# Ordering across the phase boundaries of the fused AdaLN and mixture-of-experts kernel: row-store semaphores, the hand-over from shared expert to routed slots, and the token-position matmuls

A Trainium2 kernel in raw Bass, reviewed for correctness before it was run.

## The reference

~~~python
import numpy as np
import jax
import jax.numpy as jnp
def _softmax(x, axis=-1):
    return jax.nn.softmax(x, axis=axis)
def _gelu(x):
    return jax.nn.gelu(x, approximate=True)
def _silu(x):
    return jax.nn.silu(x)
def _sigmoid(x):
    return jax.nn.sigmoid(x)
def _layernorm(x, axis=-1, eps=1e-05):
    m = jnp.mean(x, axis=axis, keepdims=True)
    v = jnp.var(x, axis=axis, keepdims=True)
    return (x - m) / jnp.sqrt(v + eps)
def _scatter_add(tgt, idx, src, axis=0):
    return tgt.at[idx].add(src)
def _segment_sum(src, seg, n):
    return jax.ops.segment_sum(src, seg, n)
kernel_name = 'mk_adaln_ffn_d1_seqx_r8_8c658a'
def setup_inputs(seed: int=0):
    np.random.seed(seed)
    _w = jnp.asarray
    def _rec_inputs():
        import jax
        import jax.numpy as jnp
        _rk = jax.random.key(seed)
        x = 7.22e-05 + 1 * jax.random.normal(jax.random.fold_in(_rk, 1), (8, 128, 512), jnp.float32)
        _lenS = 128 - jax.random.randint(jax.random.fold_in(_rk, 7), (8,), 0, max(1, 128 // 4) + 1, jnp.int32)
        _lenS2 = 128 - jax.random.randint(jax.random.fold_in(_rk, 8), (8,), 0, max(1, 128 // 4) + 1, jnp.int32)
        condB_coeff = 0.00219231 + 0.0100837 * jax.random.normal(jax.random.fold_in(_rk, 11), (8,), jnp.float32)
        _validS = jnp.arange(128)[None, :] < _lenS[:, None]
        _validS2 = jnp.arange(128)[None, :] < _lenS2[:, None]
        _causal = jnp.tril(jnp.ones((128, 128), dtype=bool))
        mask_Bx4096x4096_ik1 = jnp.where(jnp.ones((8, 512, 512), dtype=bool), 1, 0).astype(jnp.int32)
        return (x, condB_coeff, mask_Bx4096x4096_ik1)
    x, condB_coeff, mask_Bx4096x4096_ik1 = _rec_inputs()
    def _L0_cond_setup():
        import jax, jax.numpy as jnp
        import numpy as np
        B, S, D_IN, D_OUT = (4, 64, 512, 512)
        key = jax.random.key(seed)
        k1, k2, k3, k4, k5 = jax.random.split(key, 5)
        hidden_states = jax.random.normal(k1, (B, S, D_IN), dtype=jnp.float32)
        W = jax.random.normal(k2, (D_OUT, D_IN), dtype=jnp.float32) * 0.02
        b = jax.random.normal(k3, (D_OUT,), dtype=jnp.float32) * 0.02
        coeff = jax.random.normal(k4, (B,), dtype=jnp.float32) * 0.01
        mask = jax.random.randint(k5, (B, D_IN, D_OUT), 0, 2, dtype=jnp.int32)
        return {'hidden_states': hidden_states, 'W': W, 'b': b, 'coeff': coeff, 'mask': mask}
    _L0_cond_all = _L0_cond_setup()
    _L0_cond_in = {k: v for k, v in _L0_cond_all.items() if k in ('W', 'b')}
    del _L0_cond_all
    def _L0_ffn_setup():
        import jax, jax.numpy as jnp
        import numpy as np
        H = 512
        I = 256
        E = 16
        TOPK = 4
        SI = 256
        key = jax.random.key(seed)
        ks = jax.random.split(key, 9)
        s = 0.02
        return {'hidden_states': jax.random.normal(ks[0], (2, 256, H), dtype=jnp.float32), 'gate_w': jax.random.normal(ks[1], (E, H), dtype=jnp.float32) * s, 'bias': jnp.zeros((E,), dtype=jnp.float32), 'Wg': jax.random.normal(ks[2], (E, I, H), dtype=jnp.float32) * s, 'Wu': jax.random.normal(ks[3], (E, I, H), dtype=jnp.float32) * s, 'Wd': jax.random.normal(ks[4], (E, H, I), dtype=jnp.float32) * s, 'Sg': jax.random.normal(ks[5], (SI, H), dtype=jnp.float32) * s, 'Su': jax.random.normal(ks[6], (SI, H), dtype=jnp.float32) * s, 'Sd': jax.random.normal(ks[7], (H, SI), dtype=jnp.float32) * s}
    _L0_ffn_all = _L0_ffn_setup()
    _L0_ffn_in = {k: v for k, v in _L0_ffn_all.items() if k in ('gate_w', 'bias', 'Wg', 'Wu', 'Wd', 'Sg', 'Su', 'Sd')}
    del _L0_ffn_all
    return {'x': x, 'condB_coeff': condB_coeff, 'mask_Bx4096x4096_ik1': mask_Bx4096x4096_ik1, 'L0_cond_W': _L0_cond_in['W'], 'L0_cond_b': _L0_cond_in['b'], 'L0_ffn_gate_w': _L0_ffn_in['gate_w'], 'L0_ffn_bias': _L0_ffn_in['bias'], 'L0_ffn_Wg': _L0_ffn_in['Wg'], 'L0_ffn_Wu': _L0_ffn_in['Wu'], 'L0_ffn_Wd': _L0_ffn_in['Wd'], 'L0_ffn_Sg': _L0_ffn_in['Sg'], 'L0_ffn_Su': _L0_ffn_in['Su'], 'L0_ffn_Sd': _L0_ffn_in['Sd']}
def reference(x, condB_coeff, mask_Bx4096x4096_ik1, L0_cond_W, L0_cond_b, L0_ffn_gate_w, L0_ffn_bias, L0_ffn_Wg, L0_ffn_Wu, L0_ffn_Wd, L0_ffn_Sg, L0_ffn_Su, L0_ffn_Sd):
    import jax
    import jax.numpy as jnp
    def _L0_cond_ref(hidden_states, W, b, coeff, mask):
        import jax, jax.numpy as jnp
        import numpy as np
        B, S, D_IN, D_OUT = (4, 64, 512, 512)
        output = jnp.einsum('bsi,oi->bso', hidden_states, W) + b
        sign = (2 * mask - 1).astype(hidden_states.dtype)
        diff = jnp.einsum('bsi,bio->bso', hidden_states, sign)
        return output + diff * coeff[:, None, None]
    def _L0_ffn_ref(hidden_states, gate_w, bias, Wg, Wu, Wd, Sg, Su, Sd):
        import jax, jax.numpy as jnp
        import numpy as np
        H = 512
        I = 256
        E = 16
        TOPK = 4
        SI = 256
        orig_shape = hidden_states.shape
        x = hidden_states.reshape(-1, orig_shape[-1])
        scores = jax.nn.sigmoid(x @ gate_w.T) + bias
        topk_w, topk_idx = jax.lax.top_k(scores, TOPK)
        topk_w = topk_w / (jnp.sum(topk_w, axis=-1, keepdims=True) + 1e-20)
        cw = jnp.sum(jax.nn.one_hot(topk_idx, E, dtype=x.dtype) * topk_w[..., None], axis=1)
        g = jnp.einsum('th,eih->eti', x, Wg)
        u = jnp.einsum('th,eih->eti', x, Wu)
        z = jax.nn.silu(g) * u
        zw = z * cw.T[:, :, None]
        out = jnp.einsum('eti,ehi->th', zw, Wd)
        out = out + jax.nn.silu(x @ Sg.T) * (x @ Su.T) @ Sd.T
        return out.reshape(orig_shape)
    x = x + _L0_ffn_ref(_L0_cond_ref(x, L0_cond_W, L0_cond_b, condB_coeff, mask_Bx4096x4096_ik1), L0_ffn_gate_w, L0_ffn_bias, L0_ffn_Wg, L0_ffn_Wu, L0_ffn_Wd, L0_ffn_Sg, L0_ffn_Su, L0_ffn_Sd)
    return x
_drawn_inputs = setup_inputs
def setup_inputs(seed=0):
    import zlib
    import numpy as np
    out = dict(_drawn_inputs(seed))
    spreads = {'L0_ffn_bias': (0.0, 0.8)}
    factors = {'condB_coeff': 6.352,
     'L0_cond_W': 4.691,
     'L0_cond_b': 8.0,
     'L0_ffn_gate_w': 8.0,
     'L0_ffn_Wg': 8.0,
     'L0_ffn_Wu': 8.0,
     'L0_ffn_Wd': 8.0,
     'L0_ffn_Sg': 4.187,
     'L0_ffn_Su': 4.095,
     'L0_ffn_Sd': 4.143}
    for name, (base, spread) in spreads.items():
        noise = np.random.default_rng([zlib.crc32(name.encode()), seed]).standard_normal(out[name].shape)
        drawn = base * np.exp(spread * noise) if base else spread * noise
        out[name] = jnp.asarray(drawn.astype(out[name].dtype))
    for name, factor in factors.items():
        out[name] = (out[name] * factor).astype(out[name].dtype)
    return out
~~~

## The kernel before

This version failed with a semaphore race:

~~~text
SemaphoreRace: DVE (I-11576) waits for semaphore $110 hst >= 96, which can be met by SP (I-105) (incremented it to 96) and also by SP (I-107) (incremented it to 112): on hardware the wait may pass after either.
~~~

Parts that the change does not touch are left out, as marked.

~~~python
from contextlib import ExitStack
import concourse.bass as bass
from concourse import mybir
F32 = mybir.dt.float32
F32R = mybir.dt.float32r
BF16 = mybir.dt.bfloat16
I32 = mybir.dt.int32
U32 = mybir.dt.uint32
ALU = mybir.AluOpType
ACT = mybir.ActivationFunctionType
AX_X = mybir.AxisListType.X
P = 128
LOG_P = 7
TOPK = 4
WORD_BITS = 24
MARK = 64
def const_layout(E, n_slots):
    return {
        "ident": P, "before": P, "ones": P, "column": P, "slot": n_slots, "power": n_slots,
        "expert": E, "upto": E * E, "below": E * E, "run": E + 2, "token1": 1, "trash": 1,
    }
def adaln_ffn(nc, xT, x, coeff, mask, WT, bias_cond, gateT, bias_gate, WguT, WdT, SguT, SdT, consts, out):
    n_tiles = xT.shape[0]
    H = x.shape[2]
    KH = H // P
    E = gateT.shape[2]
    KI = WdT.shape[2]
    I = KI * P
    NT = n_tiles * P
    ROW = H + E
    MIN_SLOTS = TOPK * n_tiles
    MAX_SLOTS = MIN_SLOTS + E - 1
    NS = 2 * WORD_BITS
    assert MAX_SLOTS <= NS
    SH = n_tiles
    with ExitStack() as ctx:
        def sb(name, shape, dt=F32):
            return ctx.enter_context(nc.sbuf_tensor(name, shape, dt))
        def bank(name):
            return ctx.enter_context(nc.psum_tensor(name, [P, 512], F32))
        def sem(name):
            return ctx.enter_context(nc.semaphore(name))
        h_rows = nc.dram_tensor("h_rows", [NT, ROW], F32, kind="Internal").ap()
        sums = nc.dram_tensor("sums", [NT + P, H], F32, kind="Internal").ap()
# ... lines 45 to 50 left out
        raw_mask = sb("raw_mask", [P, 2, KH * H], I32)
        sign = [sb(f"sign{i}", [P, KH, H], F32R) for i in range(2)]
        raw_xT = [sb(f"raw_xT{i}", [P, KH, P]) for i in range(2)]
        xT_hi = [sb(f"xT_hi{i}", [P, KH, P], F32R) for i in range(2)]
        xT_lo = [sb(f"xT_lo{i}", [P, KH, P], F32R) for i in range(2)]
        h_nat = [sb(f"h_nat{i}", [P, H]) for i in range(2)]
        hT_hi = sb("hT_hi", [P, n_tiles, KH, P], F32R)
        hT_lo = sb("hT_lo", [P, n_tiles, KH, P], F32R)
# ... lines 59 to 64 left out
        zT_lo = [sb(f"zT_lo{i}", [P, KI, P], F32R) for i in range(2)]
        y = h_nat
        layout = const_layout(E, NS)
        k_all = sb("k_all", [P, sum(layout.values())])
        const, at = {}, 0
        for name, width in layout.items():
            const[name] = k_all[:, at:at + width]
            at += width
        before_r = sb("before_r", [P, P], F32R)
        ones_r = sb("ones_r", [P, P], F32R)
        column_b = sb("column_b", [P, P], BF16)
# ... lines 76 to 86 left out
        wk = sb("wk", [P, n_tiles, TOPK])
        cw = sb("cw", [P, n_tiles, E])
        sel = sb("sel", [P, n_tiles, E], F32R)
        sel_all = sb("sel_all", [P, E], F32R)
        pos_i = sb("pos_i", [P, n_tiles * E], I32)
# ... lines 92 to 114 left out
        AV = sb("AV", [P, n_tiles, 2, NS, E], BF16)
# ... lines 116 to 119 left out
        cw_row = sb("cw_row", [P, E])
        cw_col = sb("cw_col", [P, MAX_SLOTS])
        scratch = raw_mask[:].rearrange("p a b -> p (a b)")
        B = [scratch[:, i * NT // 2:(i + 1) * NT // 2].bitcast(BF16).rearrange("p (t c) -> p t c", t=n_tiles)
             for i in range(2)]
        def part(start, *shape):
            n = 1
            for d in shape:
                n *= d
            v = scratch[:, start:start + n].bitcast(F32)
            if len(shape) == 2:
                return v.rearrange("p (a b) -> p a b", a=shape[0])
            return v.rearrange("p (a b c) -> p a b c", a=shape[0], b=shape[1])
        hot = part(0, n_tiles, E, TOPK)
        hotw = part(n_tiles * E * TOPK, n_tiles, E, TOPK)
        ended = part(0, NS, E)
        ended_a = part(NS * E, NS, E)
        begun = part(2 * NS * E, NS, E)
        tri = part(3 * NS * E, E, E)
        at_run = part(3 * NS * E, E + 2, E)
        ps_a = [bank(f"ps_a{i}") for i in range(2)]
        ps_b = [bank(f"ps_b{i}") for i in range(2)]
        ps_t = [bank(f"ps_t{i}") for i in range(2)]
        ps_z = bank("ps_z")
        ps_g = bank("ps_g")
        (s_small, s_wst0, s_wst1, s_whi, s_wlo, s_xhi, s_xlo, s_sign, s_cond, s_h, s_hst, s_hT, s_hThi, s_hTlo,
         s_gate, s_gwhi, s_gwlo, s_sig, s_cw, s_cwst, s_sel, s_pos, s_words, s_dve, s_B, s_list, s_idx,
         s_up, s_silu, s_zmul, s_zT, s_zhi, s_zlo, s_down, s_ysh, s_yex, s_trash,
         s_guhi, s_gulo, s_dhi, s_dlo, s_xgT, s_xghi, s_xglo, s_cwsel, s_scat, s_done, s_out, s_const) = [
            sem(n) for n in (
                "small wst0 wst1 whi wlo xhi xlo sign cond h hst hT hThi hTlo gate gwhi gwlo sig cw cwst sel pos "
                "words dve B list idx up silu zmul zT zhi zlo down ysh yex trash guhi gulo dhi dlo xgT xghi xglo "
                "cwsel scat done out const").split()]
        s_xT = [sem(f"xT{i}") for i in range(2)]
        s_mask = [sem(f"mask{i}") for i in range(2)]
        s_xnat = [sem(f"xnat{i}") for i in range(2)]
        s_yst = [sem(f"yst{i}") for i in range(2)]
        s_raw = [sem(f"raw{i}") for i in range(2)]
        s_gath = [sem(f"gath{i}") for i in range(2)]
        N_SMALL = 5
        lists_after = {m: range(4 * (m - 1), 4 * m) for m in range(1, 5)}
        def slots(eng, body):
            count = [None]
            def step(s):
                def more(then, otherwise):
                    if s + 1 < MIN_SLOTS:
                        then()
                        step(s + 1)
                    elif s + 1 == MAX_SLOTS:
                        otherwise()
                    else:
                        with eng.If(count[0] > s + 1):
                            then()
                            step(s + 1)
                        with eng.Else():
                            otherwise()
                body(s, more)
            eng.wait_ge(s_words, 1)
            count[0] = eng.value_load(words[0:1, 0:1], min_val=MIN_SLOTS, max_val=MAX_SLOTS)
            step(0)
# ... lines 180 to 183 left out
            return (pair[s // WORD_BITS] >> (s % WORD_BITS)) & 1
        block = ctx.enter_context(nc.Block())
        @block.sync
        def _(sp):
            def tile_in(t):
                if t >= 2:
                    sp.wait_ge(s_xhi, t - 1)
                    sp.wait_ge(s_xlo, t - 1)
                    sp.wait_ge(s_sign, t - 1)
                sp.dma_start(raw_xT[t % 2][:], xT[t]).then_inc(s_xT[t % 2], 16)
                sp.dma_start(raw_mask[:, t % 2, :], mask[t].rearrange("p k n -> p (k n)")).then_inc(s_mask[t % 2], 16)
            sp.dma_start(raw_xT[0][:], xT[0]).then_inc(s_xT[0], 16)
            sp.dma_start(raw_gu[0][:], WT).then_inc(s_wst0, 16)
            sp.dma_start(raw_mask[:, 0, :], mask[0].rearrange("p k n -> p (k n)")).then_inc(s_mask[0], 16)
            for dst, src in ((b_cond[:], bias_cond), (c_col[:], coeff), (raw_gate[:], gateT), (b_gate[:], bias_gate),
                             (k_all[:], consts)):
                sp.dma_start(dst, src).then_inc(s_small, 16)
            tile_in(1)
            for t in range(n_tiles):
                if t + 2 < n_tiles:
                    tile_in(t + 2)
                if t == 3:
                    sp.dma_start(raw_gu[1][:], SguT).then_inc(s_wst1, 16)
                    sp.dma_start(raw_d[1][:], SdT).then_inc(s_wst1, 16)
                sp.wait_ge(s_h, 2 * (t + 1))
                sp.dma_start(h_rows[t * P:(t + 1) * P, 0:H], h_nat[t % 2][:]).then_inc(s_hst, 16)
            sp.wait_ge(s_cw, 1)
            sp.dma_start(h_rows.rearrange("(t p) c -> p t c", p=P)[:, :, H:ROW], cw[:]).then_inc(s_cwst, 16)
            def run_in(e1, i):
                sp.dma_start(raw_gu[i][:], WguT[bass.ds(e1 - 1, 1), :, :, :].rearrange("e p k n -> (e p) k n")).then_inc(s_raw[i], 16)
                sp.dma_start(raw_d[i][:], WdT[bass.ds(e1 - 1, 1), :, :, :].rearrange("e p k n -> (e p) k n")).then_inc(s_raw[i], 16)
            sp.wait_ge(s_words, 1)
            sp.wait_ge(s_whi, 2)
            sp.wait_ge(s_wlo, 2)
            for r in range(2):
                run_in(sp.value_load(runs_i[0:1, r:r + 1], min_val=1, max_val=E), r)
            def slot(s, more):
                with sp.If(sp.value_load(first_i[0:1, s:s + 1], min_val=0, max_val=1) > 0):
                    run = sp.value_load(run_i[0:1, s:s + 1], min_val=0, max_val=E - 1)
                    e1 = sp.value_load(runs_i[0:1, bass.ds(run + 2, 1)], min_val=0, max_val=E)
                    with sp.If(e1 > 0):
                        for q in (s_guhi, s_gulo, s_dhi, s_dlo):
                            sp.wait_ge(q, s + 1)
                        known = sp.value_load(runs_i[0:1, bass.ds(run + 2, 1)], min_val=1, max_val=E)
                        with sp.If((run & 1) > 0):
                            run_in(known, 1)
                        with sp.Else():
                            run_in(known, 0)
                more(lambda: None, lambda: None)
            slots(sp, slot)
            sp.wait_ge(s_done, 1)
            sp.dma_start(out.rearrange("t p h -> (t p) h"), sums[0:NT, :]).then_inc(s_out, 16)
            sp.wait_ge(s_out, 16)
        def gather(pool, s):
            if s >= 2:
                pool.wait_ge(s_xgT, s - 1)
                pool.wait_ge(s_cwsel, s - 1)
            pool.indirect_dma_start(xg[s % 2][:], None, h_rows, bass.IndirectOffsetOnAxis(ap=take_i[:, s:s + 1], axis=0))\
                .then_inc(s_gath[s % 2], 16)
        @block.gpsimd
        def _(pool):
            def split_lo(s):
                pool.wait_ge((s_wst0, s_wst1)[s], 16 * (1 + s))
                pool.wait_ge(s_whi, s + 1)
                last = pool.tensor_tensor(gu_lo[:, s], raw_gu[s][:], gu_hi[:, s], ALU.subtract)
                if s:
                    last = pool.tensor_tensor(d_lo[:, s], raw_d[s][:], d_hi[:, s], ALU.subtract)
                last.then_inc(s_wlo, 1)
            split_lo(0)
            for t in range(n_tiles):
                pool.wait_ge(s_mask[t % 2], 16 * (t // 2 + 1))
                if t >= 2:
                    pool.wait_ge(s_cond, t - 1)
                pool.tensor_scalar(sign[t % 2][:], raw_mask[:, t % 2, :], 2, -1, ALU.mult, ALU.add).then_inc(s_sign, 1)
                if t == 5:
                    split_lo(1)
            pool.wait_ge(s_small, 16 * N_SMALL)
            pool.dma_start(sums[NT:NT + P, :], b_cond[:]).then_inc(s_trash, 16)
            def residual_in(m):
                pool.dma_start(x_nat[m % 2], x[m]).then_inc(s_xnat[m % 2], 16)
            pool.wait_ge(s_xhi, n_tiles)
            pool.wait_ge(s_xlo, n_tiles)
            residual_in(0)
            residual_in(1)
            for m in range(SH):
                pool.wait_ge(s_ysh, m + 1)
                pool.dma_start(sums[m * P:(m + 1) * P, :], y[m % 2][:]).then_inc(s_yst[m % 2], 16)
                if m + 2 < SH:
                    residual_in(m + 2)
                if m == SH - 3:
                    pool.wait_ge(s_idx, 1)
                    pool.wait_ge(s_hst, 16 * n_tiles)
                    pool.wait_ge(s_cwst, 16)
                    for s in range(2):
                        gather(pool, s)
            pool.wait_ge(s_trash, 16)
            for i in range(2):
                pool.wait_ge(s_yst[i], 16 * (SH // 2))
            def scatter(s):
                pool.wait_ge(s_yex, s + 1)
                if s:
                    pool.wait_ge(s_scat, 16 * s)
                pool.indirect_dma_start(sums, bass.IndirectOffsetOnAxis(ap=give_i[:, s:s + 1], axis=0), y[s % 2][:], None,
                                        compute_op=ALU.add).then_inc(s_scat, 16)
            def slot(s, more):
                if s >= 2:
                    scatter(s - 2)
                def otherwise():
                    if s:
                        scatter(s - 1)
                    scatter(s)
                    pool.wait_ge(s_scat, 16 * (s + 1))
                    pool.sem_inc(s_done, 1)
                def then():
                    if 2 <= s + 1 < MAX_SLOTS:
                        gather(pool, s + 1)
                more(then, otherwise)
# ... lines 301 to 318 left out
        def _(act):
            def split_hi(s):
                act.wait_ge((s_wst0, s_wst1)[s], 16 * (1 + s))
                last = act.copy(gu_hi[:, s], raw_gu[s][:])
                if s:
                    last = act.copy(d_hi[:, s], raw_d[s][:])
                last.then_inc(s_whi, 1)
            def x_hi(t):
                act.wait_ge(s_xT[t % 2], 16 * (t // 2 + 1))
                if t >= 2:
                    act.wait_ge(s_cond, t - 1)
                act.copy(xT_hi[t % 2][:], raw_xT[t % 2][:]).then_inc(s_xhi, 1)
            x_hi(0)
            split_hi(0)
            act.wait_ge(s_small, 16 * N_SMALL)
            act.copy(gate_hi[:], raw_gate[:]).then_inc(s_gwhi, 1)
            for t in range(n_tiles):
                if t + 1 < n_tiles:
                    x_hi(t + 1)
                act.wait_ge(s_hT, t + 1)
                act.copy(hT_hi[:, t], ps_t[t % 2][:]).then_inc(s_hThi, 1)
                if t == 4:
                    split_hi(1)
            act.wait_ge(s_gate, n_tiles)
            act.activation(scores[:], ps_g[:, 0:n_tiles * E], ACT.Sigmoid).then_inc(s_sig, 1)
            def silu_of(m):
                act.wait_ge(s_up, m + 1)
                if m >= 2:
                    act.wait_ge(s_zT, m - 1)
                act.activation(silu[m % 2][:], ps_a[m % 2][:, 0:I], ACT.Silu).then_inc(s_silu, 1)
            def zT_hi_of(m):
                act.wait_ge(s_zT, m + 1)
                if m >= 2:
                    act.wait_ge(s_down, m - 1)
                act.copy(zT_hi[m % 2][:], ps_z[:, 0:I]).then_inc(s_zhi, 1)
            for m in range(SH):
                silu_of(m)
                if m:
                    zT_hi_of(m - 1)
                if m == 5:
                    act.wait_ge(s_raw[0], 32)
                    act.copy(gu_hi[:, 0], raw_gu[0][:]).then_inc(s_guhi, 1)
                    act.copy(d_hi[:, 0], raw_d[0][:]).then_inc(s_dhi, 1)
            zT_hi_of(SH - 1)
            def row_hi(s):
                act.wait_ge(s_xgT, s + 1)
                act.wait_ge(s_up, SH + s - 1)
                act.copy(xT_hi[s % 2][:], ps_t[s % 2][:]).then_inc(s_xghi, 1)
            def weighted(s):
                act.wait_ge(s_down, SH + s + 1)
                act.wait_ge(s_cwsel, s + 1)
                if s < 2:
                    act.wait_ge(s_yst[s % 2], 16 * (SH // 2))
                else:
                    act.wait_ge(s_scat, 16 * (s - 1))
                act.activation(y[s % 2][:], ps_b[s % 2][:], ACT.Copy, scale=cw_col[:, s:s + 1]).then_inc(s_yex, 1)
            row_hi(0)
            act.wait_ge(s_words, 1)
            word = flag_words(act, 0)
            def slot(s, more):
                if s >= 2:
                    weighted(s - 2)
                if s:
                    split_next(act, word, s - 1, lambda i: act.copy(d_hi[:, i], raw_d[i][:]), s_dhi,
                               (s_silu, SH + s), (s_down, SH + s - 1))
                    zT_hi_of(SH + s - 1)
                def rest():
                    split_next(act, word, s, lambda i: act.copy(gu_hi[:, i], raw_gu[i][:]), s_guhi,
                               (s_silu, SH + s), (s_up, SH + s))
                    silu_of(SH + s)
                def then():
                    row_hi(s + 1)
                    rest()
                def otherwise():
                    silu_of(SH + s)
                    weighted(s - 1)
                    zT_hi_of(SH + s)
                    weighted(s)
                more(then, otherwise)
            slots(act, slot)
        @block.vector
        def _(dve):
            step = [0]
            def link(ins):
                step[0] += 1
                ins.then_inc(s_dve, 1)
            def linked():
                dve.wait_ge(s_dve, step[0])
            def chain(ins):
                link(ins)
                linked()
            dve.wait_ge(s_xT[0], 16)
            def x_lo(t):
                dve.wait_ge(s_xhi, t + 1)
                if t >= 2:
                    dve.wait_ge(s_cond, t - 1)
                dve.tensor_tensor(xT_lo[t % 2][:], raw_xT[t % 2][:], xT_hi[t % 2][:], ALU.subtract).then_inc(s_xlo, 1)
            x_lo(0)
            dve.wait_ge(s_gwhi, 1)
            dve.tensor_tensor(gate_lo[:], raw_gate[:], gate_hi[:], ALU.subtract).then_inc(s_gwlo, 1)
            link(dve.tensor_copy(before_r[:], const["before"]))
            link(dve.tensor_copy(ones_r[:], const["ones"]))
            link(dve.tensor_copy(column_b[:], const["column"]))
            link(dve.tensor_scalar(slot_b[:], const["slot"].unsqueeze(2).broadcast_to([P, NS, E]), float(MARK), None, ALU.add))
            for t in range(n_tiles):
                if t + 1 < n_tiles:
                    x_lo(t + 1)
                dve.wait_ge(s_cond, t + 1)
                dve.wait_ge(s_small, 16 * N_SMALL)
                if t >= 2:
                    dve.wait_ge(s_hT, t - 1)
                    dve.wait_ge(s_hst, 16 * (t - 1))
                dve.scalar_tensor_tensor(h_nat[t % 2][:], ps_b[t % 2][:], c_col[:, t:t + 1], b_cond[:],
                                         ALU.mult, ALU.add).then_inc(s_h, 1)
                dve.wait_ge(s_h, 2 * t + 1)
                dve.tensor_tensor(h_nat[t % 2][:], h_nat[t % 2][:], ps_a[t % 2][:], ALU.add).then_inc(s_h, 1)
                dve.wait_ge(s_hThi, t + 1)
                dve.tensor_tensor(hT_lo[:, t], ps_t[t % 2][:], hT_hi[:, t], ALU.subtract).then_inc(s_hTlo, 1)
            dve.wait_ge(s_sig, 1)
            dve.wait_ge(s_sign, n_tiles)
            chain(dve.tensor_tensor(scores[:], scores[:], b_gate[:].unsqueeze(1).broadcast_to([P, n_tiles, E]), ALU.add))
            for t in range(n_tiles):
                link(dve.max(top8[:, t, :], scores[:, t, :]))
            linked()
            for t in range(n_tiles):
                link(dve.max_index(idx8[:, t, :], top8[:, t, :], scores[:, t, :]))
            link(dve.tensor_reduce(wsum[:], top8[:, :, 0:TOPK], AX_X, ALU.add))
            linked()
            link(dve.tensor_copy(idxf[:], idx8[:]))
            chain(dve.tensor_scalar(winv[:], wsum[:], 1e-20, None, ALU.add))
            for t in range(n_tiles):
                link(dve.tensor_tensor(hot[:, t], idxf[:, t, 0:TOPK].unsqueeze(1).broadcast_to([P, E, TOPK]),
                                       const["expert"].unsqueeze(2).broadcast_to([P, E, TOPK]), ALU.is_equal))
            link(dve.reciprocal(wsum[:], winv[:]))
            linked()
            with nc.allow_low_precision(reason="0 and 1"):
                dve.tensor_reduce(sel[:], hot, AX_X, ALU.add).then_inc(s_sel, 1)
            link(dve.tensor_tensor(wk[:], top8[:, :, 0:TOPK], wsum[:].unsqueeze(2).broadcast_to([P, n_tiles, TOPK]), ALU.mult))
            dve.wait_ge(s_sel, 1)
            with nc.allow_low_precision(reason="counts up to the number of tiles"):
                dve.tensor_reduce(sel_all[:], sel[:].bitcast(F32).rearrange("p t e -> p e t"), AX_X, ALU.add).then_inc(s_sel, 1)
            linked()
            for t in range(n_tiles):
                link(dve.tensor_tensor(hotw[:, t], hot[:, t], wk[:, t].unsqueeze(1).broadcast_to([P, E, TOPK]), ALU.mult))
            linked()
            dve.tensor_reduce(cw[:], hotw, AX_X, ALU.add).then_inc(s_cw, 1)
            dve.wait_ge(s_cw, 1)
            def zmul(m):
                dve.wait_ge(s_silu, m + 1)
                dve.tensor_tensor(silu[m % 2][:], silu[m % 2][:], ps_a[m % 2][:, I:2 * I], ALU.mult).then_inc(s_zmul, 1)
            def zT_lo_of(m):
                dve.wait_ge(s_zhi, m + 1)
                if m >= 2:
                    dve.wait_ge(s_down, m - 1)
                dve.tensor_tensor(zT_lo[m % 2][:], ps_z[:, 0:I], zT_hi[m % 2][:], ALU.subtract).then_inc(s_zlo, 1)
            def shared_out(m):
                dve.wait_ge(s_down, m + 1)
                dve.wait_ge(s_xnat[m % 2], 16 * (m // 2 + 1))
                dve.wait_ge(s_hst, 16 * n_tiles)
                if m >= 2:
                    dve.wait_ge(s_yst[m % 2], 16 * (m // 2))
                dve.tensor_tensor(y[m % 2][:], x_nat[m % 2], ps_b[m % 2][:], ALU.add).then_inc(s_ysh, 1)
            def tables():
                dve.wait_ge(s_pos, 1)
                pos, counts = ps_g[:, 0:n_tiles * E], ps_g[:, n_tiles * E:n_tiles * E + E]
                link(dve.tensor_copy(pos_i[:], pos))
                chain(dve.tensor_scalar(nt_i[:], counts, float(P - 1), None, ALU.add))
                chain(dve.tensor_scalar(nt_i[:], nt_i[:], LOG_P, None, ALU.arith_shift_right))
                chain(dve.tensor_copy(nt_f[:], nt_i[:]))
                by_e = [P, E, E]
                upto = const["upto"].rearrange("p (a b) -> p a b", a=E)
                below = const["below"].rearrange("p (a b) -> p a b", a=E)
                chain(dve.tensor_tensor(tri, nt_f[:].unsqueeze(1).broadcast_to(by_e), upto, ALU.mult))
                link(dve.tensor_scalar(active[:], nt_f[:], 1.0, None, ALU.min))
                chain(dve.tensor_reduce(end_f[:], tri, AX_X, ALU.add))
                link(dve.tensor_tensor(base_f[:], end_f[:], nt_f[:], ALU.subtract))
                chain(dve.tensor_tensor(tri, active[:].unsqueeze(1).broadcast_to(by_e), below, ALU.mult))
                by_s = [P, NS, E]
                slot_of = const["slot"].unsqueeze(2).broadcast_to(by_s)
                link(dve.tensor_tensor(ended, slot_of, end_f[:].unsqueeze(1).broadcast_to(by_s), ALU.is_ge))
                chain(dve.tensor_reduce(rank[:], tri, AX_X, ALU.add))
                link(dve.tensor_tensor(ended_a, ended, active[:].unsqueeze(1).broadcast_to(by_s), ALU.mult))
                link(dve.tensor_tensor(active_e[:], active[:], const["expert"], ALU.mult))
                link(dve.tensor_tensor(begun, slot_of, base_f[:].unsqueeze(1).broadcast_to(by_s), ALU.is_ge))
# ... lines 503 to 528 left out
            def places():
# ... lines 530 to 534 left out
                chain(dve.tensor_tensor(sl_f[:], sl_f[:], base_f[:].unsqueeze(1).broadcast_to([P, n_tiles, E]), ALU.add))
                chain(dve.scalar_tensor_tensor(sl_b[:], sel[:].bitcast(F32), float(MARK), sl_f[:], ALU.mult, ALU.add))
                for t in range(n_tiles):
                    link(dve.tensor_tensor(AV[:, t, 1], sl_b[:, t].unsqueeze(1).broadcast_to([P, NS, E]), slot_b[:], ALU.is_equal))
# ... lines 539 to 551 left out
            def indices():
                dve.wait_ge(s_list, E)
                chain(dve.tensor_copy(pad[:], ps_g[:, 0:NS]))
                chain(dve.scalar_tensor_tensor(found[:], ps_g[:, NS:2 * NS], float(P), pad[:], ALU.mult, ALU.add))
                link(dve.tensor_scalar(pad[:], found[:], 0.0, const["trash"], ALU.is_equal, ALU.mult))
                chain(dve.tensor_scalar(found[:], found[:], -1.0, None, ALU.add))
                link(dve.tensor_scalar(take_i[:], found[:], 0.0, None, ALU.max))
                link(dve.tensor_tensor(give_i[:], found[:], pad[:], ALU.add))
                linked()
                dve.memset(cw_row[:, 0:1], 0.0).then_inc(s_idx, 1)
            for m in range(SH):
                zmul(m)
                if m:
                    zT_lo_of(m - 1)
                    shared_out(m - 1)
                if m == 0:
                    tables()
                if m == 1:
                    places()
                if m in lists_after:
                    for e in lists_after[m]:
                        columns(e)
                if m == 4:
                    indices()
                if m == 5:
                    dve.wait_ge(s_guhi, 1)
                    dve.tensor_tensor(gu_lo[:, 0], raw_gu[0][:], gu_hi[:, 0], ALU.subtract).then_inc(s_gulo, 1)
                    dve.wait_ge(s_dhi, 1)
                    dve.tensor_tensor(d_lo[:, 0], raw_d[0][:], d_hi[:, 0], ALU.subtract).then_inc(s_dlo, 1)
            zT_lo_of(SH - 1)
            shared_out(SH - 1)
            def row_lo(s):
                dve.wait_ge(s_gath[s % 2], 16 * (s // 2 + 1))
                if s:
                    dve.wait_ge(s_cwsel, s)
                dve.tensor_tensor_reduce(cw_row[:], xg[s % 2][:, H:ROW], hot_e[:, s, :], 1.0, 0.0, ALU.mult, ALU.add,
                                         cw_col[:, s:s + 1]).then_inc(s_cwsel, 1)
                dve.wait_ge(s_xghi, s + 1)
                dve.wait_ge(s_up, SH + s - 1)
                dve.tensor_tensor(xT_lo[s % 2][:], ps_t[s % 2][:], xT_hi[s % 2][:], ALU.subtract).then_inc(s_xglo, 1)
            row_lo(0)
            word = flag_words(dve, 0)
            def less(i, lo, raw, hi, done, s):
                dve.wait_ge(done, s)
                return dve.tensor_tensor(lo[:, i], raw[i][:], hi[:, i], ALU.subtract)
            def slot(s, more):
                if s:
                    split_next(dve, word, s - 1, lambda i: less(i, d_lo, raw_d, d_hi, s_dhi, s + 1), s_dlo,
                               (s_zmul, SH + s), (s_down, SH + s - 1))
                    zT_lo_of(SH + s - 1)
                def then():
                    row_lo(s + 1)
                    split_next(dve, word, s, lambda i: less(i, gu_lo, raw_gu, gu_hi, s_guhi, s + 2), s_gulo,
                               (s_zmul, SH + s), (s_up, SH + s))
                    zmul(SH + s)
                def otherwise():
                    zmul(SH + s)
                    zT_lo_of(SH + s)
                more(then, otherwise)
            slots(dve, slot)
        @block.tensor
        def _(pe):
            def product(dst, pairs, which=None):
                n = len(pairs)
                for i in which or range(n):
                    lhs, rhs = pairs[i]
                    last = pe.matmul(dst, lhs, rhs, start=(i == 0), stop=(i == n - 1))
                return last
            def three(lhi, llo, rhi, rlo, chunks):
                hi = [(lhi[:, k], r(k)) for k in range(chunks) for r in (rhi, rlo)]
                return hi + [(llo[:, k], rhi(k)) for k in range(chunks)]
            def fixed(w, *at):
                return lambda k: w[(slice(None),) + at + (k,)]
            def cond(t):
                pe.wait_ge(s_xhi, t + 1)
                pe.wait_ge(s_xlo, t + 1)
                pe.wait_ge(s_whi, 1)
                pe.wait_ge(s_wlo, 1)
                if t >= 2:
                    pe.wait_ge(s_h, 2 * (t - 1))
                i = t % 2
                product(ps_a[i][:], three(xT_hi[i], xT_lo[i], fixed(gu_hi, 0), fixed(gu_lo, 0), KH))
                pe.wait_ge(s_sign, t + 1)
                product(ps_b[i][:], [(h[i][:, k], sign[i][:, k]) for h in (xT_hi, xT_lo) for k in range(KH)]).then_inc(s_cond, 1)
            def turn(t):
                pe.wait_ge(s_h, 2 * (t + 1))
                pe.wait_ge(s_small, 16 * N_SMALL)
                if t >= 2:
                    pe.wait_ge(s_hTlo, t - 1)
                for k in range(KH):
                    last = pe.transpose(ps_t[t % 2][:, k * P:(k + 1) * P], h_nat[t % 2][:, k * P:(k + 1) * P], const["ident"])
                last.then_inc(s_hT, 1)
            def gate(t):
                pe.wait_ge(s_hThi, t + 1)
                pe.wait_ge(s_hTlo, t + 1)
                pe.wait_ge(s_gwlo, 1)
                product(ps_g[:, t * E:(t + 1) * E], three(hT_hi[:, t], hT_lo[:, t], fixed(gate_hi), fixed(gate_lo), KH))\
                    .then_inc(s_gate, 1)
            for t in range(n_tiles + 2):
                if t < n_tiles:
                    cond(t)
                if 1 <= t <= n_tiles:
                    turn(t - 1)
                if t >= 2:
                    gate(t - 2)
            UP = 3 * KH
            THIRDS = [range(0, UP // 3), range(UP // 3, 2 * UP // 3), range(2 * UP // 3, UP)]
# ... lines 659 to 664 left out
                if part == 0 and m >= 2:
                    pe.wait_ge(s_zmul, m - 1)
                last = product(ps_a[m % 2][:], pairs, THIRDS[part])
                if part == 2:
                    last.then_inc(s_up, 1)
            def turn_z(m):
                pe.wait_ge(s_zmul, m + 1)
                if m:
                    pe.wait_ge(s_zlo, m)
                for k in range(KI):
                    last = pe.transpose(ps_z[:, k * P:(k + 1) * P], silu[m % 2][:, k * P:(k + 1) * P], const["ident"])
                last.then_inc(s_zT, 1)
            def down(m, dh, dl):
                pe.wait_ge(s_zhi, m + 1)
                pe.wait_ge(s_zlo, m + 1)
                if 2 <= m < SH + 2:
                    pe.wait_ge(s_ysh, m - 1)
                elif m >= SH + 2:
                    pe.wait_ge(s_yex, m - SH - 1)
                product(ps_b[m % 2][:], three(zT_hi[m % 2], zT_lo[m % 2], dh, dl, KI)).then_inc(s_down, 1)
            def positions():
                pe.wait_ge(s_sel, 2)
                pe.wait_ge(s_sig, 1)
                pe.wait_ge(s_dve, 2)
                flat = sel[:].rearrange("p t e -> p (t e)")
                pe.matmul(ps_g[:, 0:n_tiles * E], before_r[:], flat, start=True, stop=False)
                for t in range(n_tiles - 1):
                    n = n_tiles - 1 - t
                    pe.matmul(ps_g[:, (t + 1) * E:n_tiles * E], ones_r[:], sel[:, t:t + 1, :].broadcast_to([P, n, E]),
                              start=False, stop=(n == 1), skip_group_check=True)
                pe.matmul(ps_g[:, n_tiles * E:n_tiles * E + E], ones_r[:], sel_all[:], start=True, stop=True,
                          skip_group_check=True).then_inc(s_pos, 1)
            def make_list(e):
                pe.wait_ge(s_B, e + 1)
                for t in range(n_tiles):
                    last = pe.matmul(ps_g[:, 0:2 * NS], B[e % 2][:, t, :], AV[:, t, :, :, e],
                                     start=(e == 0 and t == 0), stop=(e == E - 1 and t == n_tiles - 1))
                last.then_inc(s_list, 1)
            def turn_rows(s):
                pe.wait_ge(s_gath[s % 2], 16 * (s // 2 + 1))
                if s >= 2:
                    pe.wait_ge(s_xglo, s - 1)
                for k in range(KH):
                    last = pe.transpose(ps_t[s % 2][:, k * P:(k + 1) * P], xg[s % 2][:, k * P:(k + 1) * P], const["ident"])
                last.then_inc(s_xgT, 1)
            pe.wait_ge(s_h, 2 * n_tiles)
            pe.wait_ge(s_hTlo, n_tiles)
            pe.wait_ge(s_whi, 2)
            pe.wait_ge(s_wlo, 2)
            sh_gu = (fixed(gu_hi, 1), fixed(gu_lo, 1))
            sh_d = (fixed(d_hi, 1), fixed(d_lo, 1))
            for m in range(SH):
                pairs = up_pairs(m, *sh_gu)
                up(m, pairs, 0)
                if m:
# ... lines 720 to 732 left out
            def run_weights(s):
# ... lines 734 to 736 left out
                def moving(w, base, n):
                    flat = w[:].rearrange("p w k n -> p (w k n)")
                    return lambda k: flat[:, bass.ds(base + k * n, n)]
                return ((moving(gu_hi, g, 2 * I), moving(gu_lo, g, 2 * I)), (moving(d_hi, d, H), moving(d_lo, d, H)))
            d_of = {-1: sh_d}
# ... lines 742 to 769 left out
def kernel(x, condB_coeff, mask_Bx4096x4096_ik1, L0_cond_W, L0_cond_b, L0_ffn_gate_w, L0_ffn_bias,
# ... lines 771 to 807 left out
    }
    nc = bacc.Bacc("TRN2", target_bir_lowering=False, num_devices=1)
    args = [nc.dram_tensor(n, a.shape, mybir.dt.from_np(a.dtype), kind="ExternalInput").ap() for n, a in arrays.items()]
    out = nc.dram_tensor("out", x.shape, F32, kind="ExternalOutput").ap()
# ... lines 812 to 815 left out
~~~

## The change

The revision gives the `h_rows` stores one semaphore per `h_nat` buffer, so that each wait counts only stores that follow one another. It moves the end of the last shared-expert tile on ScalarE and VectorE into slot 0 of the routed phase, so that row 0 of the routed work is split first and TensorE can overlap the two phases. It also reorders the prefix-count matmuls so that the accumulation ends with one matmul over all the position columns.

~~~diff
--- before.py
+++ after.py
@@ -141,17 +141,18 @@
         ps_b = [bank(f"ps_b{i}") for i in range(2)]
         ps_t = [bank(f"ps_t{i}") for i in range(2)]
         ps_z = bank("ps_z")
         ps_g = bank("ps_g")
-        (s_small, s_wst0, s_wst1, s_whi, s_wlo, s_xhi, s_xlo, s_sign, s_cond, s_h, s_hst, s_hT, s_hThi, s_hTlo,
+        (s_small, s_wst0, s_wst1, s_whi, s_wlo, s_xhi, s_xlo, s_sign, s_cond, s_h, s_hT, s_hThi, s_hTlo,
          s_gate, s_gwhi, s_gwlo, s_sig, s_cw, s_cwst, s_sel, s_pos, s_words, s_dve, s_B, s_list, s_idx,
          s_up, s_silu, s_zmul, s_zT, s_zhi, s_zlo, s_down, s_ysh, s_yex, s_trash,
          s_guhi, s_gulo, s_dhi, s_dlo, s_xgT, s_xghi, s_xglo, s_cwsel, s_scat, s_done, s_out, s_const) = [
             sem(n) for n in (
-                "small wst0 wst1 whi wlo xhi xlo sign cond h hst hT hThi hTlo gate gwhi gwlo sig cw cwst sel pos "
+                "small wst0 wst1 whi wlo xhi xlo sign cond h hT hThi hTlo gate gwhi gwlo sig cw cwst sel pos "
                 "words dve B list idx up silu zmul zT zhi zlo down ysh yex trash guhi gulo dhi dlo xgT xghi xglo "
                 "cwsel scat done out const").split()]
         s_xT = [sem(f"xT{i}") for i in range(2)]
+        s_hst = [sem(f"hst{i}") for i in range(2)]
         s_mask = [sem(f"mask{i}") for i in range(2)]
         s_xnat = [sem(f"xnat{i}") for i in range(2)]
         s_yst = [sem(f"yst{i}") for i in range(2)]
         s_raw = [sem(f"raw{i}") for i in range(2)]
@@ -205,9 +206,9 @@
                 if t == 3:
                     sp.dma_start(raw_gu[1][:], SguT).then_inc(s_wst1, 16)
                     sp.dma_start(raw_d[1][:], SdT).then_inc(s_wst1, 16)
                 sp.wait_ge(s_h, 2 * (t + 1))
-                sp.dma_start(h_rows[t * P:(t + 1) * P, 0:H], h_nat[t % 2][:]).then_inc(s_hst, 16)
+                sp.dma_start(h_rows[t * P:(t + 1) * P, 0:H], h_nat[t % 2][:]).then_inc(s_hst[t % 2], 16)
             sp.wait_ge(s_cw, 1)
             sp.dma_start(h_rows.rearrange("(t p) c -> p t c", p=P)[:, :, H:ROW], cw[:]).then_inc(s_cwst, 16)
             def run_in(e1, i):
                 sp.dma_start(raw_gu[i][:], WguT[bass.ds(e1 - 1, 1), :, :, :].rearrange("e p k n -> (e p) k n")).then_inc(s_raw[i], 16)
@@ -271,9 +272,10 @@
                 if m + 2 < SH:
                     residual_in(m + 2)
                 if m == SH - 3:
                     pool.wait_ge(s_idx, 1)
-                    pool.wait_ge(s_hst, 16 * n_tiles)
+                    for q in s_hst:
+                        pool.wait_ge(q, 16 * (n_tiles // 2))
                     pool.wait_ge(s_cwst, 16)
                     for s in range(2):
                         gather(pool, s)
             pool.wait_ge(s_trash, 16)
@@ -358,9 +360,8 @@
                 if m == 5:
                     act.wait_ge(s_raw[0], 32)
                     act.copy(gu_hi[:, 0], raw_gu[0][:]).then_inc(s_guhi, 1)
                     act.copy(d_hi[:, 0], raw_d[0][:]).then_inc(s_dhi, 1)
-            zT_hi_of(SH - 1)
             def row_hi(s):
                 act.wait_ge(s_xgT, s + 1)
                 act.wait_ge(s_up, SH + s - 1)
                 act.copy(xT_hi[s % 2][:], ps_t[s % 2][:]).then_inc(s_xghi, 1)
@@ -380,9 +381,9 @@
                     weighted(s - 2)
                 if s:
                     split_next(act, word, s - 1, lambda i: act.copy(d_hi[:, i], raw_d[i][:]), s_dhi,
                                (s_silu, SH + s), (s_down, SH + s - 1))
-                    zT_hi_of(SH + s - 1)
+                zT_hi_of(SH + s - 1)
                 def rest():
                     split_next(act, word, s, lambda i: act.copy(gu_hi[:, i], raw_gu[i][:]), s_guhi,
                                (s_silu, SH + s), (s_up, SH + s))
                     silu_of(SH + s)
@@ -426,9 +427,9 @@
                 dve.wait_ge(s_cond, t + 1)
                 dve.wait_ge(s_small, 16 * N_SMALL)
                 if t >= 2:
                     dve.wait_ge(s_hT, t - 1)
-                    dve.wait_ge(s_hst, 16 * (t - 1))
+                    dve.wait_ge(s_hst[t % 2], 16 * (t // 2))
                 dve.scalar_tensor_tensor(h_nat[t % 2][:], ps_b[t % 2][:], c_col[:, t:t + 1], b_cond[:],
                                          ALU.mult, ALU.add).then_inc(s_h, 1)
                 dve.wait_ge(s_h, 2 * t + 1)
                 dve.tensor_tensor(h_nat[t % 2][:], h_nat[t % 2][:], ps_a[t % 2][:], ALU.add).then_inc(s_h, 1)
@@ -473,9 +474,9 @@
                 dve.tensor_tensor(zT_lo[m % 2][:], ps_z[:, 0:I], zT_hi[m % 2][:], ALU.subtract).then_inc(s_zlo, 1)
             def shared_out(m):
                 dve.wait_ge(s_down, m + 1)
                 dve.wait_ge(s_xnat[m % 2], 16 * (m // 2 + 1))
-                dve.wait_ge(s_hst, 16 * n_tiles)
+                dve.wait_ge(s_hst[m % 2], 16 * (n_tiles // 2))
                 if m >= 2:
                     dve.wait_ge(s_yst[m % 2], 16 * (m // 2))
                 dve.tensor_tensor(y[m % 2][:], x_nat[m % 2], ps_b[m % 2][:], ALU.add).then_inc(s_ysh, 1)
             def tables():
@@ -577,10 +578,8 @@
                     dve.wait_ge(s_guhi, 1)
                     dve.tensor_tensor(gu_lo[:, 0], raw_gu[0][:], gu_hi[:, 0], ALU.subtract).then_inc(s_gulo, 1)
                     dve.wait_ge(s_dhi, 1)
                     dve.tensor_tensor(d_lo[:, 0], raw_d[0][:], d_hi[:, 0], ALU.subtract).then_inc(s_dlo, 1)
-            zT_lo_of(SH - 1)
-            shared_out(SH - 1)
             def row_lo(s):
                 dve.wait_ge(s_gath[s % 2], 16 * (s // 2 + 1))
                 if s:
                     dve.wait_ge(s_cwsel, s)
@@ -597,14 +596,16 @@
             def slot(s, more):
                 if s:
                     split_next(dve, word, s - 1, lambda i: less(i, d_lo, raw_d, d_hi, s_dhi, s + 1), s_dlo,
                                (s_zmul, SH + s), (s_down, SH + s - 1))
-                    zT_lo_of(SH + s - 1)
+                zT_lo_of(SH + s - 1)
                 def then():
                     row_lo(s + 1)
                     split_next(dve, word, s, lambda i: less(i, gu_lo, raw_gu, gu_hi, s_guhi, s + 2), s_gulo,
                                (s_zmul, SH + s), (s_up, SH + s))
                     zmul(SH + s)
+                    if s == 0:
+                        shared_out(SH - 1)
                 def otherwise():
                     zmul(SH + s)
                     zT_lo_of(SH + s)
                 more(then, otherwise)
@@ -686,13 +687,13 @@
                 pe.wait_ge(s_sel, 2)
                 pe.wait_ge(s_sig, 1)
                 pe.wait_ge(s_dve, 2)
                 flat = sel[:].rearrange("p t e -> p (t e)")
-                pe.matmul(ps_g[:, 0:n_tiles * E], before_r[:], flat, start=True, stop=False)
                 for t in range(n_tiles - 1):
                     n = n_tiles - 1 - t
                     pe.matmul(ps_g[:, (t + 1) * E:n_tiles * E], ones_r[:], sel[:, t:t + 1, :].broadcast_to([P, n, E]),
-                              start=False, stop=(n == 1), skip_group_check=True)
+                              start=(t == 0), stop=False, skip_group_check=True)
+                pe.matmul(ps_g[:, 0:n_tiles * E], before_r[:], flat, start=False, stop=True, skip_group_check=True)
                 pe.matmul(ps_g[:, n_tiles * E:n_tiles * E + E], ones_r[:], sel_all[:], start=True, stop=True,
                           skip_group_check=True).then_inc(s_pos, 1)
             def make_list(e):
                 pe.wait_ge(s_B, e + 1)
~~~

## The check

The check is the build for the chip, then a run in the instruction-level simulator with its race detector on. The run must end, and the outputs must be finite and agree with the reference within bounds. The ways it can end:

A. it passes
B. a data race: two accesses to the same memory (SBUF, PSUM or DRAM) that nothing orders, a PSUM bank conflict among them
C. a semaphore race: a wait that different increments can meet, or an increment or clear that is not ordered with a wait and can change what the wait sees
D. deadlock or hang: instructions wait on each other for ever, whether the build finds the cycle, the simulator stops, or the run times out
E. NaN or inf turns up in an output or on the way
F. wrong values: finite, but they differ from the reference by more than the check allows
G. a read of memory that was never written or still holds another tile's data, or an access out of bounds
H. the build refuses the kernel: no space, an operand or instruction that the hardware rules do not allow, or a check of the builder such as low-precision accumulation
I. the chip stops the program with an error

## The review, before the run

The numbers are `n_tiles` = SH = 8, E = 16, MIN_SLOTS = 32. Part of the TensorE code is not shown.

**Row-store semaphores.** The old single counter let stores t-2 and t-1 be in flight together. The Trainium skill's DMA page warns that two in-flight DMAs on one semaphore can fill each other's count.
- Store t now increments `s_hst[t % 2]`, and VectorE waits for `16 * (t // 2)`. For t=7 that is 48, met by stores 1, 3 and 5.
- Store 7 needs `s_h` at 16, which comes after that wait. Store 5 was issued only after VectorE had seen store 3. Each parity is therefore a chain.
- `shared_out` and the gather wait for 64, the final count of each semaphore. The gather loops over both, so all the row stores to `h_rows` have landed.
- `shared_out(m)` overwrites only `h_nat[m % 2]`, so waiting on one parity is enough.
- The unpacked tuple and the name string each lose exactly one entry.

**Other DMA counters.** `s_xT`, `s_mask`, `s_xnat`, `s_yst` and `s_gath` are per parity, and each reissue follows a consumer's wait. Scatters are serial through `s_scat`. `s_small` and `s_wst1` are awaited only at their final values.

**Hand-over, ScalarE.** The order is now `row_hi(0)`, then in slot 0 `zT_hi_of(7)`, `row_hi(1)`, the split and `silu_of(8)`.
- `row_hi(0)` needs `s_xgT` 1, hence gather 0. The Pool engine issues it at m=5, after `s_ysh` 6 and `s_idx`; neither needs the moved code.
- `zT_hi_of(7)` needs `s_zT` 8 and `s_down` 6.
- `d_of = {-1: sh_d}` indicates that TensorE runs `down(7)` inside slot 0. `turn_rows(0)` must come before slot 0's up-projection. Under that order `row_hi(0)` can come first, as it now does.

**Hand-over, VectorE.** The order is `row_lo(0)`, `zT_lo_of(7)`, `row_lo(1)`, the split, `zmul(8)`, `shared_out(7)`.
- `down(7)` needs `s_zhi` 8, `s_zlo` 8 and `s_ysh` 6, all available before `shared_out(7)` waits for `s_down` 8.
- `down(8)` needs `s_ysh` 7. `down(9)` needs 8 and runs only after slot 0.
- Slot 0 always takes `then()` because 1 < 32, so `shared_out(7)` runs exactly once.
- Pool blocks at m=7 until `s_ysh` 8. Gathers 0 and 1 are already issued, and gather 2 is first needed by slot 1's `then()`. No cycle appears.

**Buffers across the hand-over.**
- `zT_hi[1]` and `zT_lo[1]` are reused after `s_down` 6, which covers `down(5)`.
- `ps_z` is refilled only after `s_zlo`.
- `ps_b[1]` is held for `shared_out(7)` by `down(9)`'s wait.
- `y[1]` is handed to `weighted(1)` through `s_yst[1]` at 64.
- `silu[0]` is reused after `s_zT` 7.
- Weight half 1 is overwritten through splits given `(s_up, 8)` and `(s_down, 8)`, after the shared expert's last reads. The body of `split_next` is not shown.

**Positions.** The first matmul, `start=(t == 0)`, now writes columns 16:128. The later prefix matmuls accumulate, and `before_r` covers 0:128 with `start=False`.
- Columns 0:16 still hold gate logits. By the Trainium skill's PSUM page, a starting matmul clears the written-bits of the whole 2 KiB bank in the quadrants it writes.
- So `before_r` overwrites 0:16 and adds on 16:128, which is the same sum as before.
- The counts matmul then clears bits but not data. `make_list` starts its own group later.
- `s_sig` orders the sigmoid's read before these writes, and `s_pos` orders the table reads after them.
- The operands are 0/1 values and small counts, so the order of summation loses nothing.

**Least trust.** The TensorE slot body is hidden. Were `down(7)` issued ahead of `turn_rows(0)`, ScalarE and TensorE would wait on each other; `d_of` argues against that. The previous run stopped in the first phase, so that run did not exercise the routed phase. The `start=False` write to columns 0:16 comes next, since it depends on bank-wide clearing.

Chances: A 62, B 6, C 9, D 9, E 2, F 6, G 2, H 3, I 1.

Forecast: A.

## The result

The version passed the check.

## Why

The one earlier run shown reported a semaphore race at a VectorE wait for `hst >= 96`. By count, `16 * (t - 1)` is 96 only at t = 7. Store 5 brings the old counter to 96 and store 6 brings it to 112.

Store 6 waits for `s_h` at 14, which VectorE reaches at the end of trip 6, before the trip-7 wait. Nothing made store 5 land before store 6 was issued, so either could be the one that let the wait pass.

**Row stores now.** Store t increments `s_hst[t % 2]`, and VectorE waits with `dve.wait_ge(s_hst[t % 2], 16 * (t // 2))`.
- For t = 7 the value is 48: stores 1, 3 and 5. Store 7 needs `s_h` at 16, which follows that wait.
- Store 5 needs `s_h` at 12, reached in trip 5 after the wait for 32. So no two stores of one parity are in flight together.
- `shared_out` waits for one parity at 64, which is enough because it rewrites only `h_nat[m % 2]`. The gathers may read any row, so Pool loops over both semaphores.
- Leaving `16 * (t - 1)` on the split semaphores would hang: at t = 3 it asks `s_hst[1]` for 32, of which store 1 gives 16 and store 3 comes only after that wait (not run).

**Shared expert into slot 0.** VectorE runs `row_lo(0)`, `zT_lo_of(7)`, `row_lo(1)`, the split, `zmul(8)`, then `shared_out(7)`.
- `down(7)` needs `s_ysh` at 6, so it does not need the moved call. `down(8)` needs 7. `down(9)`, which rewrites `ps_b[1]`, needs 8.
- The placement under `if s == 0` matters. On VectorE, slot 1 begins its `then()` with `row_lo(2)`, and a `shared_out(7)` placed at the end of that `then()` would come after it. On Pool, `pool.wait_ge(s_ysh, m + 1)` at m = 7 comes before gather 2.
- With `if s == 1`, `row_lo(2)` would wait for gather 2, while Pool waited for the later `shared_out(7)`: a deadlock (not run).
- Slot 0 always takes `then()`, since `s + 1 < MIN_SLOTS` is 1 < 32. The call therefore runs exactly once.

**Position counts in `ps_g`.** The first matmul, `start=(t == 0)`, writes columns 16:128 and clears the written-bits of the whole bank.
- Columns 0:16 then hold old gate logits with clear bits. `before_r` with `start=False` overwrites them and adds on 16:128.
- Had the simulator kept set bits on 0:16, tile 0's positions would contain logits. The pass agrees with the bank-wide reading.
- `start=True` on the `before_r` matmul would overwrite the counts that the `ones_r` matmuls had put in 16:128, for tiles 1 to 7 (not run).
- With no start at all, columns 112:128 would add onto gate 7's logits, because that group's bits are still set (not run).

**What is not settled.** The report named trip 7; why an earlier trip was not named first is not worked out here. TensorE's order in slot 0 and the body of `split_next` are left out. The pass shows that they fit the new order on ScalarE and VectorE. No run shows whether the old order would have hung, or whether the old matmul order in `positions` would have passed. Three changes arrived together; the earlier report bears on the first only.

## On a chip

The Trainium skill's PSUM page reports bank-wide clearing measured on trn2, so the `start=False` write to columns 0:16 should behave the same there. Nothing shown tells whether the chip's Sigmoid results match the simulator's closely enough to keep every top-4 choice, or its Silu results closely enough to stay within the bounds. The scatter also needs destination rows that are distinct within one DMA, and the contents of `const["trash"]` are not printed.

## The review in hindsight

The forecast was right. The deciding step for the reported race was the chain argument: "Store 5 was issued only after VectorE had seen store 3." It checks that each increment cannot start before the previous one has been awaited, which is stronger than checking that totals match. The walk through `s_ysh` 6, 7 and 8 against `down(7)`, `down(8)` and `down(9)` covered the `s_ysh` waits of the hand-over, and the written-bits were worked out column by column.

The order of `down(7)` and `turn_rows(0)` on TensorE was taken from `d_of = {-1: sh_d}`. The review marked it as the place of least trust, which was fair for lines that are left out.

## What to carry to other kernels

When a DMA semaphore is awaited at intermediate values, check that no increment past an awaited value can be issued until the increments which that value counts have been awaited; with one semaphore per buffer in flight, check that each reissue follows a wait for that buffer's previous transfer, and recount the targets per buffer. When the tail of one phase moves into the first trip of the next, list each wait that now comes before it on its own engine and each wait on another engine that it must satisfy. When accumulating matmuls are reordered, follow the written-bits of every column in the bank, including columns that the starting matmul does not write.
